# A change to a kernel

A Trainium2 kernel in raw Bass for eight cores. Each change is traced through the code before it is run; then its result is given, and at the end why.

## The inputs

From the reference program:

~~~python
kernel_name = 'mk_prb_d1_jaxref_2048_5a4065'
def setup_inputs(seed: int = 0):
    np.random.seed(seed)
    _w = jnp.asarray
    def _L0_attn_setup():
        import jax, jax.numpy as jnp
        import numpy as np
        NUM_HEADS = 16
        LN_EPS = 1e-05
        def _rope(x):
            S, D = (x.shape[-2], x.shape[-1])
            rot = D // 2
            inv_freq = 1.0 / 10000.0 ** (jnp.arange(0, rot, 2, dtype=jnp.float32) / rot)
            ang = jnp.arange(S, dtype=jnp.float32)[:, None] * inv_freq[None, :]
            ang = jnp.repeat(ang, 2, axis=-1)
            cos, sin = (jnp.cos(ang), jnp.sin(ang))
            xr, xp = (x[..., :rot], x[..., rot:])
            x1, x2 = (xr[..., 0::2], xr[..., 1::2])
            rot_half = jnp.stack((-x2, x1), axis=-1).reshape(xr.shape)
            xr = xr * cos + rot_half * sin
            return jnp.concatenate([xr, xp], axis=-1)
        key = jax.random.key(seed)
        k1, k2, k3 = jax.random.split(key, 3)
        B, S, D = (4, 2048, 2048)
        X = jax.random.normal(k1, (B, S, D), dtype=jnp.float32)
        ln_w = jnp.ones((D,), dtype=jnp.float32)
        ln_b = jnp.zeros((D,), dtype=jnp.float32)
        W_in = jax.random.normal(k2, (D, 3 * D), dtype=jnp.float32) * 0.02
        W_out = jax.random.normal(k3, (D, D), dtype=jnp.float32) * 0.02
        return {'X': X, 'ln_w': ln_w, 'ln_b': ln_b, 'W_in': W_in, 'W_out': W_out}
    _L0_attn_in = _L0_attn_setup()
    def _L0_ffn_setup():
        import jax, jax.numpy as jnp
        import numpy as np
        ZERO_POINT = 128.0
        def _dequant(wq, scale):
            return (wq.astype(jnp.float32) - ZERO_POINT) * scale[:, None]
        key = jax.random.key(seed)
        ks = jax.random.split(key, 7)
        H, I = (2048, 8192)
        B, S = (2, 2048)
        hidden_state = jax.random.normal(ks[0], (B, S, H), dtype=jnp.float32)
        gate_w = jax.random.randint(ks[1], (I, H), 0, 256, dtype=jnp.int32)
        up_w = jax.random.randint(ks[2], (I, H), 0, 256, dtype=jnp.int32)
        down_w = jax.random.randint(ks[3], (H, I), 0, 256, dtype=jnp.int32)
        gate_scale = jax.random.uniform(ks[4], (I,), dtype=jnp.float32) * 0.02
        up_scale = jax.random.uniform(ks[5], (I,), dtype=jnp.float32) * 0.02
        down_scale = jax.random.uniform(ks[6], (H,), dtype=jnp.float32) * 0.02
        return {'hidden_state': hidden_state, 'gate_w': gate_w, 'gate_scale': gate_scale, 'up_w': up_w, 'up_scale': up_scale, 'down_w': down_w, 'down_scale': down_scale}
    _L0_ffn_in = _L0_ffn_setup()
    _d = {
        "L0_attn_X": _L0_attn_in["X"],
        "L0_attn_ln_w": _L0_attn_in["ln_w"],
        "L0_attn_ln_b": _L0_attn_in["ln_b"],
        "L0_attn_W_in": _L0_attn_in["W_in"],
        "L0_attn_W_out": _L0_attn_in["W_out"],
        "L0_ffn_gate_w": _L0_ffn_in["gate_w"],
        "L0_ffn_gate_scale": _L0_ffn_in["gate_scale"],
        "L0_ffn_up_w": _L0_ffn_in["up_w"],
        "L0_ffn_up_scale": _L0_ffn_in["up_scale"],
        "L0_ffn_down_w": _L0_ffn_in["down_w"],
        "L0_ffn_down_scale": _L0_ffn_in["down_scale"],
    }
    _x0 = _d["L0_attn_X"]
    _d["L0_attn_X"] = jax.random.normal(jax.random.fold_in(jax.random.key(seed), 1), (4, 2048, 2048), dtype=_x0.dtype)
    del _x0
    return _d
~~~

## The kernel

This version passes the check below. Parts that the changes do not touch are left out, as marked.

~~~python
import math
from contextlib import ExitStack
import numpy as np
import ml_dtypes
import concourse.bass as bass
import concourse.mybir as mybir
from concourse.bass_utils import run_bass_kernel_spmd
F32 = mybir.dt.float32
BF16 = mybir.dt.bfloat16
AF = mybir.ActivationFunctionType
ALU = mybir.AluOpType
AX = mybir.AxisListType
BF = ml_dtypes.bfloat16
B, S, D, NH, DH, II = 4, 2048, 2048, 16, 128, 8192
ND = D // 128
NT = S // 128
NTO = 8
NI = II // 128
SCALE = 1.0 / math.sqrt(DH)
EPS = 1e-5
INV_D = 1.0 / D
def tiles_of(p):
    if p:
        return ([(k + x, t) for k, n in (("Q", 2), ("K", 4)) for t in range(n) for x in "RP"]
                + [("V", t) for t in range(16)])
    out = []
    for t in range(4):
        if t < 2:
            out += [("QR", t), ("QP", t)]
        out += [("KR", t), ("KP", t)] + [("V", 4 * t + i) for i in range(4)]
    return out
TILES = [tiles_of(p) for p in range(8)]
PLACE = [{t: i for i, t in enumerate(ts)} for ts in TILES]
TURNS = [[t for t in ts if t[0][1:] == "R"] for ts in TILES]
SQUARES = [("Q", 0, 0), ("Q", 1, 0), ("K", 0, 0), ("K", 1, 0), ("K", 0, 1), ("K", 1, 1)]
def plan_of(p):
    work = []
    for i, (kind, t) in enumerate(TILES[p]):
        work += [(0.5 if kind == "V" else 1.0, ("mm", i, c)) for c in range(ND)]
        if kind[1:] == "P":
            work.append((1.0, ("turn", i // 2)))
    total, done, steps = sum(w for w, _ in work), 0.0, [[] for _ in range(64)]
    for w, item in work:
        steps[min(63, int(64 * done / total))].append(item)
        done += w
    for j in range(12):
        steps[44 + 2 * (j // 2)].append(("norm", j))
    return steps
PLAN = [None] + [plan_of(p) for p in range(1, 8)]
BATCHES = [[0], [1], [2], [3], [4, 5, 6, 7], [8, 9, 10, 11], [12, 13, 14, 15]]
class Program:
    def __init__(self, nc, st):
        self.nc = nc
        d = {}
        def din(name, shape, dtype):
            d[name] = nc.dram_tensor(name, shape, dtype, kind="ExternalInput").ap()
        din("xb", [S, D], F32)
        din("wip", [24, 128, 4096], F32)
        din("wop", [4, 128, 8192], F32)
        din("gbp", [32, 128, 4096], BF16)
        din("ubp", [32, 128, 4096], BF16)
# ... lines 62 to 71 left out
        d["out"] = nc.dram_tensor("out", [NTO * 128, D], F32, kind="ExternalOutput").ap()
        d["xns"] = nc.dram_tensor("xns", [128, ND, 1024], BF16, kind="Internal").ap()
        d["ctxs"] = nc.dram_tensor("ctxs", [NH, 128, 1024], BF16, kind="Internal").ap()
        self.d = d
        def at(name, shape, dtype, offset):
            return nc.alloc_sbuf_tensor_at(name, shape, dtype, offset=offset)
# ... lines 78 to 80 left out
        self.ones_bb = at("ones_bb", [128, 128], BF16, c + 512)
# ... lines 82 to 103 left out
        self.mx = at("mx", [128, 2, 6], F32, c + 5568)
# ... lines 105 to 122 left out
        self.rs = at("rs", [128, 512], F32, 214784)
        self.sqb = at("sqb", [128, 1024], BF16, 216832)
        self.ctx = [at(f"ctx{i}", [128, 2 * 1024], BF16, 218880 + 4096 * i) for i in range(2)]
        xt_at = [a + 32768, a + 40960, a + 49152, a + 57344, 177920, 186112, 194304, 112384,
                 a + 49152, a + 57344, 177920, 186112, 194304, 112384, 136960, 218880]
        self.xt = [at(f"xt{t}", [128, D], F32, o) for t, o in enumerate(xt_at)]
        self.xnst = [at("xnst0", [128, 8, 512], BF16, 136960), at("xnst1", [128, 8, 512], BF16, 218880)]
        self.bt = [at(f"bt{i}", [128, 128], F32, 202496 + 512 * i) for i in range(4)]
        self.ri = at("ri", [128, 512], F32, 206592)
        self.ctxf = at("ctxf", [128, NH * 1024], BF16, a)
        self.wob = [at(f"wob{i}", [128, 8192], BF16, a + 32768 + 16384 * i) for i in range(2)]
        self.wof = [at(f"wof{i}", [128, 512], F32, 218880 + 2048 * i) for i in range(4)]
        self.acc = at("out_acc", [128, NTO * D], F32, 87808)
        self.hfm = at("hfm", [128, NI * 512], BF16, a)
        self.xnfm = at("xnfm", [128, ND * 1024], BF16, 153344)
        self.wstage = at("wstage", [128, 16384], BF16, 186112)
        self.sgp = at("sgp", [128, 512], F32, 218880)
        self.sup = at("sup", [128, 512], F32, 220928)
# ... lines 141 to 145 left out
        self.bank = [nc.alloc_psum_tensor(f"bank{i}", [128, 512], F32) for i in range(8)]
# ... lines 147 to 151 left out
        self.ptu = b[6]
        self.pmi = b[7]
        self.po = b[0:2]
        self.pg, self.pu, self.pd = b[0:2], b[2:4], b[0:4]
        self.phs, self.sst = b[4], b[6]
        sem = lambda name: st.enter_context(nc.semaphore(name))
# ... lines 158 to 172 left out
        self.s_ri = sem("s_ri")
# ... lines 174 to 179 left out
        self.s_pj = sem("s_pj")
        self.s_ev = sem("s_ev")
        self.s_tu = sem("s_tu")
        self.s_ta = sem("s_ta")
        self.s_ts = sem("s_ts")
        self.s_ro = sem("s_ro")
        self.s_sq = sem("s_sq")
        self.s_nm = sem("s_nm")
        self.s_nr = sem("s_nr")
        self.s_bi = sem("s_bi")
        self.s_ms = sem("s_ms")
# ... lines 191 to 194 left out
        self.s_dn = sem("s_dn")
        self.s_rc = sem("s_rc")
        self.s_cx = sem("s_cx")
        self.s_cd = [sem(f"s_cd{i}") for i in range(2)]
        self.s_cl = sem("s_cl")
        self.s_wol = [sem(f"s_wol{i}") for i in range(4)]
        self.s_woc = sem("s_woc")
        self.s_po = sem("s_po")
        self.s_poe = sem("s_poe")
        self.s_xl = sem("s_xl")
        self.s_ds = [sem(f"s_ds{i}") for i in range(2)]
        self.s_r1p = sem("s_r1p")
        self.s_lg = [sem(f"s_lg{i}") for i in range(2)]
        self.s_lu = [sem(f"s_lu{i}") for i in range(2)]
        self.s_ld = [sem(f"s_ld{i}") for i in range(2)]
        self.s_g = sem("s_g")
# ... lines 211 to 226 left out
    def evicted(self, p, tile):
        return 28 * p + PLACE[p][tile] + 1
    def turned(self, p, tile):
        return 6 * p + TURNS[p].index(tile) + 1
    def sync(self, e):
# ... lines 232 to 254 left out
        e.wait_ge(self.s_xd[1], 32)
        self.load_x(e, 15)
        self.load_w(e, 3)
        self.load_w(e, 4)
        for i, (name, dst) in enumerate([("gscp", self.gsc), ("uscp", self.usc)]):
            e.dma_start(out=dst[:, :], in_=d[name][:, :]).then_inc(self.s_const[6 + i], 16)
        for g in range(8):
            if g < 7:
                self.load_w(e, 3 * (g + 1) + 2)
            if g:
                self.spill_ctx(e, 2 * g - 1)
            if g < 6:
                self.load_w(e, 3 * (g + 2))
            if g < 7:
                self.spill_ctx(e, 2 * g)
            if g < 6:
                self.load_w(e, 3 * (g + 2) + 1)
        for q in range(2):
            e.wait_ge(self.s_cd[q], 16 * 7)
        e.wait_ge(self.s_pj, 28 * 8)
        for n in range(4):
            self.load_wo(e, n)
        for h in range(14):
            e.dma_start(out=self.ctxf[:, h * 1024:(h + 1) * 1024], in_=d["ctxs"][h, :, :]).then_inc(self.s_cl, 16)
        for n in range(4, 32):
            self.load_wo(e, n)
        e.wait_ge(self.s_cx, 32)
        for q in range(2):
            e.dma_start(out=self.xnfm[:, q * 8192:(q + 1) * 8192], in_=d["xns"][:, 8 * q:8 * q + 8, :]
                        ).then_inc(self.s_xl, 16)
        for n in range(32, 48):
            self.load_wo(e, n)
        for i in range(2):
            self.load_gu(e, 0, i)
        for n in range(48, 64):
            self.load_wo(e, n)
        e.wait_ge(self.s_woc, 64)
        for tg in range(2):
            for fg in range(2):
# ... lines 294 to 311 left out
    def load_x(self, e, t):
        e.dma_start(out=self.xt[t][:, :], in_=self.d["xb"][t * 128:(t + 1) * 128, :]).then_inc(self.s_ldx[t], 16)
    def load_w(self, e, j):
        for q in range(8):
            n = 8 * j + q
            if n >= 4:
                e.wait_ge(self.s_wc, n - 3)
            e.dma_start(out=self.wf32[n % 4][:, :], in_=self.d["wip"][j, :, q * 512:(q + 1) * 512]
                        ).then_inc(self.s_wl[n % 4], 16)
    def spill_x(self, e, k):
        for q in range(2):
            e.wait_ge(self.s_tn, 16 * k + 8 * q + 8)
            e.dma_start(out=self.d["xns"][:, 8 * q:8 * q + 8, k * 512:(k + 1) * 512], in_=self.xnst[q][:, :, :]
                        ).then_inc(self.s_xd[q], 16)
    def spill_ctx(self, e, h):
        e.wait_ge(self.s_cx, 2 * h + 2)
        e.dma_start(out=self.d["ctxs"][h, :, :], in_=self.ctx[h // 2 % 2][:, (h % 2) * 1024:(h % 2 + 1) * 1024]
                    ).then_inc(self.s_cd[h % 2], 16)
    def load_wo(self, e, n):
        if n >= 4:
            e.wait_ge(self.s_woc, n - 3)
        e.dma_start(out=self.wof[n % 4][:, :], in_=self.d["wop"][n // 16, :, (n % 16) * 512:(n % 16 + 1) * 512]
                    ).then_inc(self.s_wol[n % 4], 16)
    def load_gu(self, e, tg, i):
        n, par = tg * 32 + i, i % 2
        if i < 2:
            if tg:
                e.wait_ge(self.s_dp, tg * 16)
        else:
            e.wait_ge(self.s_u, (n - 2) * 2 + 2)
        e.dma_start(out=self.gb2[par], in_=self.d["gbp"][i, :, :]).then_inc(self.s_lg[par], 16)
        e.dma_start(out=self.ub2[par], in_=self.d["ubp"][i, :, :]).then_inc(self.s_lu[par], 16)
    def load_ds(self, e, tg, fg):
        e.dma_start(out=self.dsc[fg % 2][:, :], in_=self.d["dsp"][fg, :, :]).then_inc(self.s_ds[fg % 2], 16)
    def tensor(self, e):
        self.first_tensor(e)
        self.attn_tensor(e)
        self.out_tensor(e)
        self.ffn_tensor(e)
    def first_tensor(self, e):
        e.wait_ge(self.s_const[2], 16)
        e.wait_ge(self.s_vconst, 4)
        for k in range(4):
            if k < 2:
                e.wait_ge(self.s_bt, 4 * k + 4)
                if k:
                    e.wait_ge(self.s_ri, k)
                for i in range(4):
                    m = e.transpose(self.pmi[:, i * 128:(i + 1) * 128], self.bt[i][:, :], self.idf[:, :])
# ... lines 361 to 391 left out
    def proj_tensor(self, e, p, i, c):
        kind, t = TILES[p][i]
        n = 28 * p + i
        if c == 0 and n >= 2:
            e.wait_ge(self.s_ev, n - 1)
        if kind == "V":
            m = e.matmul(self.pj[n % 2][:, 0:256],
                         self.xn2[t // 4][:, c * 512 + (t % 4) * 128:c * 512 + (t % 4) * 128 + 128],
                         self.wbf[2][:, c * 256:c * 256 + 256], start=(c == 0), stop=(c == ND - 1))
        else:
            half = 128 if kind[1] == "P" else 0
            m = e.matmul(self.pj[n % 2][:, :],
                         self.wbf[0 if kind[0] == "Q" else 1][:, c * 256 + half:c * 256 + half + 128],
                         self.xn2[t][:, c * 512:c * 512 + 512], start=(c == 0), stop=(c == ND - 1))
        if c == ND - 1:
            m.then_inc(self.s_pj, 1)
    def turn_tensor(self, e, p, r):
        n = 6 * p + r
        e.wait_ge(self.s_ev, self.evicted(p, TURNS[p][r]))
        if p == 0 and r == 0:
            e.wait_ge(self.s_const[3], 16)
        if n:
            e.wait_ge(self.s_ts, n)
        e.matmul(self.ptu[:, :], self.pm[:, :], self.rraw[n % 2][:, :], start=True, stop=True
                 ).then_inc(self.s_tu, 1)
    def norm_tensor(self, e, p, j):
        e.wait_ge(self.s_sq, 6 * p + j // 2 + 1)
        if 12 * p + j:
            e.wait_ge(self.s_nr, 12 * p + j)
        if p and j in (0, 10):
            e.wait_ge(self.s_rc, 4 * (p - 1) + (2 if j == 0 else 3))
        if p == 0 and j == 0:
            e.wait_ge(self.s_ri, 2)
        e.matmul(self.pmi[:, :], self.ones_bb[:, :], self.sqb[:, (j % 2) * 512:(j % 2) * 512 + 512],
                 start=True, stop=True).then_inc(self.s_nm, 1)
    def attn_tensor(self, e):
        for n in range(64 * 8):
            g, s = n // 64, n % 64
            hh, qg, kb = s // 32, s // 16 % 2, s % 16
            if s == 0:
                e.wait_ge(self.s_ro, 6 * g + 6)
                e.wait_ge(self.s_ev, max(self.evicted(g, ("QP", 1)), self.evicted(g, ("KP", 3))))
            if n >= 2:
                e.wait_ge(self.s_ex, n - 1)
            else:
                e.wait_ge(self.s_te, 64)
            e.matmul(self.psc[n % 2][:, :], self.k2[g % 2][:, hh * 2048 + kb * 128:hh * 2048 + (kb + 1) * 128],
                     self.q2[g % 2][:, hh * 1024 + qg * 512:hh * 1024 + qg * 512 + 512],
                     start=True, stop=True).then_inc(self.s_ms, 1)
            if g < 7:
                p = g + 1
                for what in PLAN[p][s]:
                    if what[0] == "mm":
                        i, c = what[1:]
                        if c == 0 and TILES[p][i] == ("QR", 0):
                            e.wait_ge(self.s_wc, 24 * p + 8)
                        if c == 0 and TILES[p][i] == ("KR", 0):
                            e.wait_ge(self.s_wc, 24 * p + 16)
                        if c == 0 and TILES[p][i] == ("V", 0):
                            e.wait_ge(self.s_wc, 24 * p + 24)
                        self.proj_tensor(e, p, i, c)
                    elif what[0] == "turn":
                        self.turn_tensor(e, p, what[1])
                    else:
                        self.norm_tensor(e, p, what[1])
            if n >= 2:
                self.context_tensor(e, n - 2)
            if kb == 5 and n >= 16:
                self.den_tensor(e, n // 16 - 1)
        self.context_tensor(e, 510)
        self.context_tensor(e, 511)
    def context_tensor(self, e, m):
        g, u, kb = m // 64, m // 16, m % 16
        hh = m % 64 // 32
        e.wait_ge(self.s_ex, m + 1)
        if m % 64 < 16:
            e.wait_ge(self.s_ev, self.evicted(g, ("V", kb)))
        if kb == 0 and u >= 2:
            e.wait_ge(self.s_cx, u - 1)
        e.matmul(self.pcx[u % 2][:, :], self.v2[g % 2][:, kb * 256 + hh * 128:kb * 256 + (hh + 1) * 128],
                 self.ebig[:, kb * 512:kb * 512 + 512], start=(kb == 0), stop=(kb == 15)).then_inc(self.s_av, 1)
    def den_tensor(self, e, u):
        e.wait_ge(self.s_es, u + 1)
        if u:
            e.wait_ge(self.s_rc, u)
        p = u // 4 + 1
        e.wait_ge(self.s_nr, 12 * p + (0, 0, 10, 12)[u % 4] if p < 8 else 12 * 8)
        e.matmul(self.pmi[:, :], self.ones_f[:, :], self.es[u % 2][:, :], start=True, stop=True
                 ).then_inc(self.s_dn, 1)
    def out_tensor(self, e):
        e.wait_ge(self.s_ev, 28 * 8)
        e.wait_ge(self.s_cl, 16 * 14)
        e.wait_ge(self.s_woc, 16)
        for h in range(14):
            self.outproj(e, 0, h)
        self.den_tensor(e, 31)
        for h in range(14):
            self.outproj(e, 1, h)
        e.wait_ge(self.s_cx, 32)
        for n in (0, 1):
            for h in (14, 15):
                self.outproj(e, n, h)
        for n in range(2, 32):
            if n % 8 == 0:
                e.wait_ge(self.s_woc, 2 * n + 16)
            e.wait_ge(self.s_poe, n - 1)
            for h in range(NH):
                self.outproj(e, n, h)
    def outproj(self, e, n, h):
        fg, tb = n // NTO, n % NTO
        m = e.matmul(self.po[n % 2][:, :], self.ctxf[:, h * 1024 + tb * 128:h * 1024 + (tb + 1) * 128],
                     self.wob[fg % 2][:, h * 512:(h + 1) * 512], start=(h == 0), stop=(h == NH - 1))
        if h == NH - 1:
            m.then_inc(self.s_po, 1)
    def ffn_tensor(self, e):
        e.wait_ge(self.s_poe, 32)
        for tg in range(2):
            for ic in range(NI):
                isc, i2, sl = ic // 2, ic % 2, ic % 2
                n, par = tg * NI + ic, isc % 2
                for gate in (True, False):
                    wsem = self.s_lg[par] if gate else self.s_lu[par]
                    if i2 == 0:
                        e.wait_ge(wsem, 16 * (tg * 16 + isc // 2 + 1))
                    if ic >= 2:
                        e.wait_ge(self.s_sg if gate else self.s_su, n - 1)
                    elif tg:
                        e.wait_ge(self.s_tv, 16 * tg)
                    src = self.gb2[par] if gate else self.ub2[par]
                    dst = self.pg[sl] if gate else self.pu[sl]
                    for c in range(ND):
                        m = e.matmul(dst[:, :], src[:, c * 256 + i2 * 128:c * 256 + i2 * 128 + 128],
                                     self.xnfm[:, c * 1024 + tg * 512:c * 1024 + tg * 512 + 512],
                                     start=(c == 0), stop=(c == ND - 1))
                    m.then_inc(self.s_g if gate else self.s_u, 1)
                    if gate and ic >= 2:
                        self.hsum_tensor(e, tg, ic - 2)
            self.hsum_tensor(e, tg, NI - 2)
            self.hsum_tensor(e, tg, NI - 1)
            for fg in range(4):
                for pc in range(4):
                    m16, par = fg * 4 + pc, pc % 2
                    e.wait_ge(self.s_ld[par], 16 * (tg * 8 + m16 // 2 + 1))
                    if m16 == 0:
                        e.wait_ge(self.s_h, tg * NI + NI)
                        e.wait_ge(self.s_he, tg + 1)
                        e.wait_ge(self.s_sg, tg * NI + NI)
                        e.wait_ge(self.s_su, tg * NI + NI)
                    for tb in range(4):
                        if pc == 0 and fg:
                            e.wait_ge(self.s_tv, tg * 16 + (fg - 1) * 4 + tb + 1)
                        for i in range(16):
                            m = e.matmul(self.pd[tb][:, :],
                                         self.hfm[:, (pc * 16 + i) * 512 + tb * 128:(pc * 16 + i) * 512 + tb * 128 + 128],
                                         self.dw2[par][:, i * 512:(i + 1) * 512],
                                         start=(pc == 0 and i == 0), stop=False)
                        if tb == 3:
                            m.then_inc(self.s_dp, 1)
                        if pc == 3:
                            e.matmul(self.pd[tb][:, :], self.hsr[0:1, tb * 128:(tb + 1) * 128],
                                     self.n128[0:1, :], start=False, stop=True).then_inc(self.s_dt, 1)
    def hsum_tensor(self, e, tg, ic):
        e.wait_ge(self.s_h, tg * NI + ic + 1)
        if ic == 0 and tg:
            e.wait_ge(self.s_he, tg)
        e.matmul(self.phs[:, :], self.ones_bb[:, :], self.hfm[:, ic * 512:(ic + 1) * 512],
                 start=(ic == 0), stop=(ic == NI - 1)).then_inc(self.s_hs, 1)
    def vmark(self, inst):
        inst.then_inc(self.s_vself, 1)
        self.nv += 1
    def vector(self, e):
        for dst, val in ((self.ones_bb, 1.0), (self.ones_f, 1.0), (self.n128, -128.0), (self.eps_c, EPS)):
            e.memset(dst[:, :], val).then_inc(self.s_vconst, 1)
        self.first_vector(e)
        self.attn_vector(e)
        self.ffn_vector(e)
# ... lines 568 to 616 left out
    def rows_vector(self, e, k):
        e.wait_ge(self.s_ri, k + 1)
        for c in range(ND):
            n = 16 * k + c
            if k and c % 8 == 0:
                e.wait_ge(self.s_xd[c // 8], 16)
            e.wait_ge(self.s_te, n + 1)
            e.tensor_mul(self.xnst[c // 8][:, c % 8, :], self.pst[n % 4][:, :], self.ri[:, :]
                         ).then_inc(self.s_tn, 1)
    def turn_vector(self, e, p, r):
        kind, t = TURNS[p][r]
        n = 6 * p + r
        e.wait_ge(self.s_tu, n + 1)
        if n:
            e.wait_ge(self.s_ro, n)
        else:
            e.wait_ge(self.s_const[5], 16)
        e.tensor_mul(self.rs[:, :], self.ptu[:, :], self.sin[:, t * 512:(t + 1) * 512]).then_inc(self.s_ts, 1)
        dst, size = (self.q2[p % 2], 1024) if kind[0] == "Q" else (self.k2[p % 2], 2048)
        e.wait_ge(self.s_ta, n + 1)
        e.wait_ge(self.s_ts, n + 1)
        for h in range(2):
            m = e.tensor_add(dst[64 * h:64 * h + 64, h * size + t * 512:h * size + t * 512 + 512],
                             self.ra[n % 2][64 * h:64 * h + 64, :], self.rs[64 * h:64 * h + 64, :])
        m.then_inc(self.s_ro, 1)
    def norm_vector(self, e, p, j):
        kind, h, half = SQUARES[j // 2]
        o = (0 if kind == "Q" else 2 + 2 * half) + j % 2
        e.wait_ge(self.s_nm, 12 * p + j + 1)
        e.reduce_max(self.mx[:, h, o:o + 1], self.pmi[:, :], axis=AX.X).then_inc(self.s_nr, 1)
    def bound_vector(self, e, p):
        e.wait_ge(self.s_nr, 12 * p + 12)
        self.vmark(e.reduce_max(self.qm[:, :], self.mx[:, :, 0:2], axis=AX.X))
        self.vmark(e.reduce_max(self.km[:, :], self.mx[:, :, 2:6], axis=AX.X))
        e.wait_ge(self.s_vself, self.nv)
        self.vmark(e.tensor_add(self.qm[:, :], self.qm[:, :], self.km[:, :]))
        e.wait_ge(self.s_vself, self.nv)
        if p >= 2:
            e.wait_ge(self.s_ex, 64 * (p - 1))
        e.tensor_scalar(self.biasc[p % 2][:, :], self.qm[:, :], -0.5 * SCALE, None, ALU.mult).then_inc(self.s_bi, 1)
    def attn_vector(self, e):
        for n in range(64 * 8):
            g, s, u, kb = n // 64, n % 64, n // 16, n % 16
            if kb == 0 and u:
                self.sum_vector(e, u - 1, 2)
            if kb == 8:
                self.sum_vector(e, u, 0)
            if kb == 12:
                self.sum_vector(e, u, 1)
            if kb == 6 and u:
                self.scale_vector(e, u - 1)
            if g < 7:
                for what in PLAN[g + 1][s]:
                    if what[0] == "turn":
                        self.turn_vector(e, g + 1, what[1])
                    if what[0] == "norm":
                        self.norm_vector(e, g + 1, what[1])
                if s == 55:
                    self.bound_vector(e, g + 1)
        self.sum_vector(e, 31, 2)
        self.scale_vector(e, 31)
    def sum_vector(self, e, u, part):
        t, eb = self.tsum, self.ebig
        if part == 0:
            e.wait_ge(self.s_ex, 16 * u + 8)
            if u:
                e.wait_ge(self.s_es, u)
            e.tensor_add(t[:, :], eb[:, 0:2048], eb[:, 2048:4096]).then_inc(self.s_sm, 1)
            return
        o = 2048 + 2048 * part
        e.wait_ge(self.s_ex, 16 * u + 8 + 4 * part)
        e.wait_ge(self.s_sm, 3 * u + part)
        e.tensor_add(t[:, :], t[:, :], eb[:, o:o + 2048]).then_inc(self.s_sm, 1)
        if part == 2:
            e.wait_ge(self.s_sm, 3 * u + 3)
            self.vmark(e.tensor_add(t[:, 0:1024], t[:, 0:1024], t[:, 1024:2048]))
            e.wait_ge(self.s_vself, self.nv)
            if u >= 2:
                e.wait_ge(self.s_dn, u - 1)
            e.tensor_add(self.es[u % 2][:, :], t[:, 0:512], t[:, 512:1024]).then_inc(self.s_es, 1)
    def scale_vector(self, e, u):
        g, h, qg = u // 4, u // 2, u % 2
        e.wait_ge(self.s_dn, u + 1)
        if u:
            e.wait_ge(self.s_cx, u)
        e.reciprocal(self.rb[:, :], self.pmi[:, :]).then_inc(self.s_rc, 1)
        e.wait_ge(self.s_rc, u + 1)
        e.wait_ge(self.s_av, 16 * u + 16)
        if g < 7:
            if g >= 2:
                e.wait_ge(self.s_cd[h % 2], 16 * (g - 1))
            dst, o = self.ctx[g % 2], h % 2 * 1024 + qg * 512
        else:
            dst, o = self.ctxf, h * 1024 + qg * 512
        e.tensor_mul(dst[:, o:o + 512], self.pcx[u % 2][:, :], self.rb[:, :]).then_inc(self.s_cx, 1)
# ... lines 712 to 744 left out
    def amark(self, inst):
        inst.then_inc(self.s_aself, 1)
        self.na += 1
    def scalar(self, e):
        self.first_scalar(e)
        self.attn_scalar(e)
        self.out_scalar(e)
        self.ffn_scalar(e)
    def first_scalar(self, e):
# ... lines 754 to 761 left out
        for k in range(4):
            if k < 2:
                e.wait_ge(self.s_bT, k + 1)
                if k:
                    e.wait_ge(self.s_tn, 16 * k)
                e.activation(self.ri[:, :], self.pmi[:, :], AF.Copy).then_inc(self.s_ri, 1)
            for c in range(ND):
                n = 16 * k + c
# ... lines 770 to 782 left out
    def stats_scalar(self, e, b):
        ts = BATCHES[b]
        lo, hi = ts[0], ts[-1] + 1
        e.wait_ge(self.s_mv, hi)
        self.amark(e.activation(self.lnv[:, lo:hi], self.mv[:, lo:hi, 1], AF.Ln, bias=self.eps_c[:, :]))
        e.wait_ge(self.s_aself, self.na)
        e.activation(self.rstd[:, lo:hi], self.lnv[:, lo:hi], AF.Exp, scale=-0.5).then_inc(self.s_rs, 1)
        e.wait_ge(self.s_v1, b + 1)
        self.amark(e.activation(self.ln2[:, lo:hi], self.v1[:, lo:hi], AF.Ln, bias=self.eps_c[:, :]))
        e.wait_ge(self.s_aself, self.na)
        e.activation(self.ir2[:, lo:hi], self.ln2[:, lo:hi], AF.Exp, scale=0.5)
        e.activation(self.r2[:, lo:hi], self.ln2[:, lo:hi], AF.Exp, scale=-0.5).then_inc(self.s_r2, 1)
    def evict_scalar(self, e, p, i):
        kind, t = TILES[p][i]
        n = 28 * p + i
        src = self.pj[n % 2]
        e.wait_ge(self.s_pj, n + 1)
        if kind == "V":
            if p >= 2:
                e.wait_ge(self.s_av, 64 * (p - 1))
            e.activation(self.v2[p % 2][:, t * 256:(t + 1) * 256], src[:, 0:256], AF.Copy).then_inc(self.s_ev, 1)
        elif kind[1] == "R":
            r = 6 * p + TURNS[p].index((kind, t))
            if r >= 2:
                e.wait_ge(self.s_tu, r - 1)
                e.wait_ge(self.s_ta, r - 1)
            e.activation(self.rraw[r % 2][:, :], src[:, :], AF.Copy).then_inc(self.s_ev, 1)
        else:
            dst, size = (self.q2[p % 2], 1024) if kind[0] == "Q" else (self.k2[p % 2], 2048)
            e.activation(dst[0:64, size + t * 512:size + t * 512 + 512], src[0:64, :], AF.Copy)
            e.activation(dst[64:128, t * 512:t * 512 + 512], src[64:128, :], AF.Copy).then_inc(self.s_ev, 1)
    def square_scalar(self, e, p, j):
        kind, h, half = SQUARES[j]
        if 6 * p + j:
            e.wait_ge(self.s_nm, 12 * p + 2 * j)
        e.wait_ge(self.s_ro, self.turned(p, (kind + "R", 2 * half + 1)))
        e.wait_ge(self.s_ev, self.evicted(p, (kind + "P", 2 * half + 1)))
        if kind == "Q":
            src = self.q2[p % 2][:, h * 1024:(h + 1) * 1024]
        else:
            src = self.k2[p % 2][:, h * 2048 + half * 1024:h * 2048 + half * 1024 + 1024]
        e.activation(self.sqb[:, :], src, AF.Square).then_inc(self.s_sq, 1)
    def attn_scalar(self, e):
        for n in range(64 * 8):
            g, s, u, kb = n // 64, n % 64, n // 16, n % 16
            hh = s // 32
            e.wait_ge(self.s_ms, n + 1)
            if s == 0:
                e.wait_ge(self.s_bi, g + 1)
            if u:
                e.wait_ge(self.s_av, n - 15)
                if kb in (0, 8, 12):
                    e.wait_ge(self.s_sm, 3 * (u - 1) + {0: 1, 8: 2, 12: 3}[kb])
            e.activation(self.ebig[:, kb * 512:kb * 512 + 512], self.psc[n % 2][:, :], AF.Exp,
                         bias=self.biasc[g % 2][:, hh:hh + 1], scale=SCALE).then_inc(self.s_ex, 1)
            if g < 7:
                for what in PLAN[g + 1][s]:
                    if what[0] == "mm" and what[2] == ND - 1:
                        self.evict_scalar(e, g + 1, what[1])
                if s in (43, 45, 47, 49, 51, 53):
                    self.square_scalar(e, g + 1, (s - 43) // 2)
    def out_scalar(self, e):
        for n in range(32):
            fg, tb = n // NTO, n % NTO
            e.wait_ge(self.s_po, n + 1)
            e.activation(self.acc[:, tb * D + fg * 512:tb * D + fg * 512 + 512], self.po[n % 2][:, :], AF.Copy
                         ).then_inc(self.s_poe, 1)
    def ffn_scalar(self, e):
        d = self.d
        for tg in range(2):
            for ic in range(NI):
                n, sl = tg * NI + ic, ic % 2
                e.wait_ge(self.s_g, n + 1)
                if ic:
                    e.wait_ge(self.s_h, n)
                elif tg == 0:
                    e.wait_ge(self.s_woc, 64)
                elif tg:
                    e.wait_ge(self.s_ga, 16 * tg)
                e.activation(self.sgp[:, :], self.pg[sl][:, :], AF.Silu, scale=self.gsc[:, ic:ic + 1]
                             ).then_inc(self.s_sg, 1)
                e.wait_ge(self.s_u, n + 1)
                e.activation(self.sup[:, :], self.pu[sl][:, :], AF.Identity, scale=self.usc[:, ic:ic + 1]
                             ).then_inc(self.s_su, 1)
            for fg in range(4):
                for t4 in range(4):
                    n, t = tg * 16 + fg * 4 + t4, tg * 4 + t4
                    if n:
                        e.wait_ge(self.s_ax, n)
                    e.dma_start(out=self.xst[:, :], in_=d["xb"][t * 128:(t + 1) * 128, fg * 512:(fg + 1) * 512]
                                ).then_inc(self.s_xs, 16)
                    e.wait_ge(self.s_ad, n + 1)
                    e.dma_start(out=d["out"][t * 128:(t + 1) * 128, fg * 512:(fg + 1) * 512],
                                in_=self.acc[:, t * D + fg * 512:t * D + fg * 512 + 512]).then_inc(self.s_st, 16)
    def gpsimd(self, e):
        self.cast_pool(e, 0)
# ... lines 879 to 891 left out
        for g in range(7):
            p = g + 1
            for s in range(64):
                for what in PLAN[p][s]:
                    if what[0] == "turn":
                        self.turn_pool(e, p, what[1])
                if s < 16 and s % 2:
                    self.cast_part(e, 3 * p + 2, s // 2)
                if p < 7 and 16 <= s < 32 and s % 2:
                    self.cast_part(e, 3 * p + 3, (s - 16) // 2)
                if p < 7 and 40 <= s < 56 and s % 2:
                    self.cast_part(e, 3 * p + 4, (s - 40) // 2)
        e.wait_ge(self.s_pj, 28 * 8)
        for n in range(64):
            e.wait_ge(self.s_wol[n % 4], 16 * (n // 4 + 1))
            if n >= 32 and n % 16 == 0:
                e.wait_ge(self.s_po, 8 * (n // 16 - 1))
            e.tensor_copy(self.wob[n // 16 % 2][:, (n % 16) * 512:(n % 16 + 1) * 512], self.wof[n % 4][:, :]
                          ).then_inc(self.s_woc, 1)
        for tg in range(2):
            for ic in range(NI):
                n = tg * NI + ic
                e.wait_ge(self.s_su, n + 1)
                if ic == 0:
                    if tg:
                        e.wait_ge(self.s_dt, 16 * tg)
                    else:
                        e.wait_ge(self.s_po, 32)
                e.tensor_mul(self.hfm[:, ic * 512:(ic + 1) * 512], self.sgp[:, :], self.sup[:, :]
                             ).then_inc(self.s_h, 1)
            for fg in range(4):
                for tb in range(4):
                    n, t = tg * 16 + fg * 4 + tb, tg * 4 + tb
                    a = self.acc[:, t * D + fg * 512:t * D + fg * 512 + 512]
                    e.wait_ge(self.s_tv, n + 1)
                    e.tensor_add(a, a, self.sgp[:, :]).then_inc(self.s_ga, 1)
    def cast_pool(self, e, j):
        for q in range(8):
            self.cast_part(e, j, q)
    def cast_part(self, e, j, q):
        p, w, n = j // 3, j % 3, 8 * j + q
        e.wait_ge(self.s_wl[n % 4], 16 * (n // 4 + 1))
        if q == 0 and p:
            e.wait_ge(self.s_pj, self.evicted(p - 1, (("QP", 1), ("KP", 3), ("V", 15))[w]))
        e.tensor_copy(self.wbf[w][:, q * 512:(q + 1) * 512], self.wf32[n % 4][:, :]).then_inc(self.s_wc, 1)
    def rows_pool(self, e, k):
        e.wait_ge(self.s_sc, 4 + k)
        for t in range(4 * k, 4 * k + 4):
            e.tensor_scalar(self.xt[t][:, :], self.xt[t][:, :], self.sc[:, t:t + 1], self.nm[:, t:t + 1],
                            ALU.mult, ALU.add).then_inc(self.s_xhp, 1)
    def turn_pool(self, e, p, r):
        kind, t = TURNS[p][r]
        n = 6 * p + r
        e.wait_ge(self.s_ev, self.evicted(p, (kind, t)))
        if n == 0:
            e.wait_ge(self.s_const[4], 16)
        if n >= 2:
            e.wait_ge(self.s_ro, n - 1)
        e.tensor_mul(self.ra[n % 2][:, :], self.rraw[n % 2][:, :], self.cos[:, t * 512:(t + 1) * 512]
                     ).then_inc(self.s_ta, 1)
def build_program():
    nc = bass.Bass("TRN2", target_bir_lowering=False)
    with ExitStack() as st:
        p = Program(nc, st)
        with nc.Block() as blk:
            blk.sync(p.sync)
            blk.tensor(p.tensor)
            blk.vector(p.vector)
            blk.scalar(p.scalar)
            blk.gpsimd(p.gpsimd)
    return nc
def host_prep(inputs):
    X = np.asarray(inputs["L0_attn_X"], dtype=np.float32)
# ... lines 965 to 982 left out
    wop = np.empty((4, 128, 8192), np.float32)
    for fg in range(4):
        blk = W_out[:, fg * 512:(fg + 1) * 512]
        wop[fg] = blk.reshape(16, 128, 512).transpose(1, 0, 2).reshape(128, 8192)
    def pack_gu(wq):
        a = wq.astype(np.float32).astype(BF)
        a = a.reshape(32, 256, 16, 128)
        return np.ascontiguousarray(a.transpose(0, 3, 2, 1)).reshape(32, 128, 4096)
# ... lines 991 to 1025 left out
def kernel(**inputs):
    in_maps = host_prep(inputs)
    nc = build_program()
    res = run_bass_kernel_spmd(nc, in_maps, core_ids=list(range(8)))
    Y = np.empty((B, S, D), np.float32)
    for c in range(8):
        b, qh = c // 2, c % 2
        off = qh * 1024
        Y[b, off:off + 1024, :] = res.results[c]["out"]
    return Y
~~~

## The check

Each version is built for the chip and then run in the instruction-level simulator with its race detector on. The run must end, and the outputs must be finite and agree with the reference within bounds. A version can fail by a data race, a semaphore race, a deadlock, NaN or inf, wrong values, a read of memory that it has not written, or a refusal by the build. The simulator fills memory that was never written with NaN and refuses most reads of bytes that still belong to an earlier tile.

## Change 1, to the kernel above

~~~diff
--- before.py
+++ after.py
@@ -33,6 +33,10 @@
 PLACE = [{t: i for i, t in enumerate(ts)} for ts in TILES]
 TURNS = [[t for t in ts if t[0][1:] == "R"] for ts in TILES]
 SQUARES = [("Q", 0, 0), ("Q", 1, 0), ("K", 0, 0), ("K", 1, 0), ("K", 0, 1), ("K", 1, 1)]
+SQUARE_STEP = [20, 29, 39, 43, 47, 52]
+NORM_STEP = [25, 28, 31, 35, 41, 42, 45, 46, 50, 51, 55, 58]
+NORM_TURN = [False] * 4 + [True, False] * 3 + [True, True]
+DEN_STEP = [5] * 7 + [7]
 def plan_of(p):
     work = []
     for i, (kind, t) in enumerate(TILES[p]):
@@ -44,9 +48,14 @@
         steps[min(63, int(64 * done / total))].append(item)
         done += w
     for j in range(12):
-        steps[44 + 2 * (j // 2)].append(("norm", j))
+        steps[NORM_STEP[j]].append(("norm", j))
     return steps
 PLAN = [None] + [plan_of(p) for p in range(1, 8)]
+EARLY = [0, 1, 2, 4, 5, 7]
+FILL = [[] for _ in range(64)]
+for _i in range(len(EARLY) * 14):
+    FILL[24 + _i * 40 // (len(EARLY) * 14)].append((_i // 14, _i % 14))
+LATE = [8, 9] + EARLY + [3, 6] + list(range(10, 32))
 BATCHES = [[0], [1], [2], [3], [4, 5, 6, 7], [8, 9, 10, 11], [12, 13, 14, 15]]
 class Program:
     def __init__(self, nc, st):
@@ -131,7 +140,8 @@
         self.ri = at("ri", [128, 512], F32, 206592)
         self.ctxf = at("ctxf", [128, NH * 1024], BF16, a)
         self.wob = [at(f"wob{i}", [128, 8192], BF16, a + 32768 + 16384 * i) for i in range(2)]
-        self.wof = [at(f"wof{i}", [128, 512], F32, 218880 + 2048 * i) for i in range(4)]
+        self.wof = [[at(f"wof{w}{i}", [128, 512], F32, o + 2048 * i) for i in range(4)]
+                    for w, o in enumerate((208640, 218880))]
         self.acc = at("out_acc", [128, NTO * D], F32, 87808)
         self.hfm = at("hfm", [128, NI * 512], BF16, a)
         self.xnfm = at("xnfm", [128, ND * 1024], BF16, 153344)
@@ -201,6 +211,9 @@
         self.s_woc = sem("s_woc")
         self.s_po = sem("s_po")
         self.s_poe = sem("s_poe")
+        self.s_pf = sem("s_pf")
+        self.s_pp = sem("s_pp")
+        self.s_poa = sem("s_poa")
         self.s_xl = sem("s_xl")
         self.s_ds = [sem(f"s_ds{i}") for i in range(2)]
         self.s_r1p = sem("s_r1p")
@@ -258,25 +271,30 @@
         self.load_w(e, 4)
         for i, (name, dst) in enumerate([("gscp", self.gsc), ("uscp", self.usc)]):
             e.dma_start(out=dst[:, :], in_=d[name][:, :]).then_inc(self.s_const[6 + i], 16)
-        for g in range(8):
-            if g < 7:
-                self.load_w(e, 3 * (g + 1) + 2)
+        for g in range(7):
+            self.load_w(e, 3 * (g + 1) + 2)
             if g:
                 self.spill_ctx(e, 2 * g - 1)
             if g < 6:
                 self.load_w(e, 3 * (g + 2))
-            if g < 7:
-                self.spill_ctx(e, 2 * g)
+            self.spill_ctx(e, 2 * g)
             if g < 6:
                 self.load_w(e, 3 * (g + 2) + 1)
+        e.wait_ge(self.s_ro, 6 * 8)
+        e.wait_ge(self.s_pj, 28 * 8)
+        for n in range(8):
+            self.load_wo(e, n)
+        for q in range(2):
+            e.wait_ge(self.s_cd[q], 16 * 6)
+        for h in range(12):
+            self.load_ctx(e, h)
+        self.spill_ctx(e, 13)
+        for n in range(8, 16):
+            self.load_wo(e, n)
         for q in range(2):
             e.wait_ge(self.s_cd[q], 16 * 7)
-        e.wait_ge(self.s_pj, 28 * 8)
-        for n in range(4):
-            self.load_wo(e, n)
-        for h in range(14):
-            e.dma_start(out=self.ctxf[:, h * 1024:(h + 1) * 1024], in_=d["ctxs"][h, :, :]).then_inc(self.s_cl, 16)
-        for n in range(4, 32):
+            self.load_ctx(e, 12 + q)
+        for n in range(16, 32):
             self.load_wo(e, n)
         e.wait_ge(self.s_cx, 32)
         for q in range(2):
@@ -327,10 +345,12 @@
         e.wait_ge(self.s_cx, 2 * h + 2)
         e.dma_start(out=self.d["ctxs"][h, :, :], in_=self.ctx[h // 2 % 2][:, (h % 2) * 1024:(h % 2 + 1) * 1024]
                     ).then_inc(self.s_cd[h % 2], 16)
+    def load_ctx(self, e, h):
+        e.dma_start(out=self.ctxf[:, h * 1024:(h + 1) * 1024], in_=self.d["ctxs"][h, :, :]).then_inc(self.s_cl, 16)
     def load_wo(self, e, n):
         if n >= 4:
             e.wait_ge(self.s_woc, n - 3)
-        e.dma_start(out=self.wof[n % 4][:, :], in_=self.d["wop"][n // 16, :, (n % 16) * 512:(n % 16 + 1) * 512]
+        e.dma_start(out=self.wof[n >= 16][n % 4][:, :], in_=self.d["wop"][n // 16, :, (n % 16) * 512:(n % 16 + 1) * 512]
                     ).then_inc(self.s_wol[n % 4], 16)
     def load_gu(self, e, tg, i):
         n, par = tg * 32 + i, i % 2
@@ -412,18 +432,30 @@
             e.wait_ge(self.s_const[3], 16)
         if n:
             e.wait_ge(self.s_ts, n)
+        if p and r == 0:
+            e.wait_ge(self.s_nr, 12 * p)
         e.matmul(self.ptu[:, :], self.pm[:, :], self.rraw[n % 2][:, :], start=True, stop=True
                  ).then_inc(self.s_tu, 1)
     def norm_tensor(self, e, p, j):
         e.wait_ge(self.s_sq, 6 * p + j // 2 + 1)
-        if 12 * p + j:
-            e.wait_ge(self.s_nr, 12 * p + j)
-        if p and j in (0, 10):
-            e.wait_ge(self.s_rc, 4 * (p - 1) + (2 if j == 0 else 3))
-        if p == 0 and j == 0:
-            e.wait_ge(self.s_ri, 2)
-        e.matmul(self.pmi[:, :], self.ones_bb[:, :], self.sqb[:, (j % 2) * 512:(j % 2) * 512 + 512],
+        if p == 0:
+            if j:
+                e.wait_ge(self.s_nr, j)
+            else:
+                e.wait_ge(self.s_ri, 2)
+        elif NORM_TURN[j]:
+            if j == 4:
+                e.wait_ge(self.s_ts, 6 * p + 6)
+            else:
+                e.wait_ge(self.s_nr, 12 * p + (j if j == 11 else j - 1))
+        elif j in (0, 5):
+            e.wait_ge(self.s_rc, 4 * (p - 1) + (1 if j == 0 else 2))
+        else:
+            e.wait_ge(self.s_nr, 12 * p + (j if j < 4 else j - 1))
+        e.matmul(self.nbank(p, j)[:, :], self.ones_bb[:, :], self.sqb[:, (j % 2) * 512:(j % 2) * 512 + 512],
                  start=True, stop=True).then_inc(self.s_nm, 1)
+    def nbank(self, p, j):
+        return self.ptu if p and NORM_TURN[j] else self.pmi
     def attn_tensor(self, e):
         for n in range(64 * 8):
             g, s = n // 64, n % 64
@@ -454,9 +486,12 @@
                         self.turn_tensor(e, p, what[1])
                     else:
                         self.norm_tensor(e, p, what[1])
+            else:
+                for k, h in FILL[s]:
+                    self.early_tensor(e, k, h)
             if n >= 2:
                 self.context_tensor(e, n - 2)
-            if kb == 5 and n >= 16:
+            if kb == DEN_STEP[g] and n >= 16:
                 self.den_tensor(e, n // 16 - 1)
         self.context_tensor(e, 510)
         self.context_tensor(e, 511)
@@ -475,36 +510,58 @@
         if u:
             e.wait_ge(self.s_rc, u)
         p = u // 4 + 1
-        e.wait_ge(self.s_nr, 12 * p + (0, 0, 10, 12)[u % 4] if p < 8 else 12 * 8)
+        if u == 0:
+            e.wait_ge(self.s_nr, 12)
+        elif p < 8 and u % 4 in (1, 2):
+            e.wait_ge(self.s_nr, 12 * p + (4 if u % 4 == 1 else 10))
         e.matmul(self.pmi[:, :], self.ones_f[:, :], self.es[u % 2][:, :], start=True, stop=True
                  ).then_inc(self.s_dn, 1)
+    def early_tensor(self, e, k, h):
+        if h == 0:
+            if k == 0:
+                e.wait_ge(self.s_ev, 28 * 8)
+                e.wait_ge(self.s_cl, 16 * 14)
+                e.wait_ge(self.s_woc, 16)
+            if k >= 2:
+                e.wait_ge(self.s_pp, k - 1)
+        tb = EARLY[k]
+        m = e.matmul(self.po[k % 2][:, :], self.ctxf[:, h * 1024 + tb * 128:h * 1024 + (tb + 1) * 128],
+                     self.wob[0][:, h * 512:(h + 1) * 512], start=(h == 0), stop=(h == 13))
+        if h == 13:
+            m.then_inc(self.s_pf, 1)
     def out_tensor(self, e):
-        e.wait_ge(self.s_ev, 28 * 8)
-        e.wait_ge(self.s_cl, 16 * 14)
-        e.wait_ge(self.s_woc, 16)
+        e.wait_ge(self.s_woc, 32)
+        e.wait_ge(self.s_pp, 5)
         for h in range(14):
-            self.outproj(e, 0, h)
+            self.outproj(e, 0, h, 0)
         self.den_tensor(e, 31)
+        e.wait_ge(self.s_pp, 6)
         for h in range(14):
-            self.outproj(e, 1, h)
+            self.outproj(e, 1, h, 0)
         e.wait_ge(self.s_cx, 32)
-        for n in (0, 1):
+        for i in (0, 1):
             for h in (14, 15):
-                self.outproj(e, n, h)
-        for n in range(2, 32):
-            if n % 8 == 0:
-                e.wait_ge(self.s_woc, 2 * n + 16)
-            e.wait_ge(self.s_poe, n - 1)
-            for h in range(NH):
-                self.outproj(e, n, h)
-    def outproj(self, e, n, h):
-        fg, tb = n // NTO, n % NTO
-        m = e.matmul(self.po[n % 2][:, :], self.ctxf[:, h * 1024 + tb * 128:h * 1024 + (tb + 1) * 128],
-                     self.wob[fg % 2][:, h * 512:(h + 1) * 512], start=(h == 0), stop=(h == NH - 1))
+                self.outproj(e, i, h, 0)
+        for i in range(2, 32):
+            if i in (16, 24):
+                e.wait_ge(self.s_woc, 2 * i + 16)
+            if i < 4:
+                e.wait_ge(self.s_poe, i - 1)
+            elif i < 10:
+                e.wait_ge(self.s_poa, i - 3)
+            else:
+                e.wait_ge(self.s_poe, i - 7)
+            first = 14 if i < 8 else 0
+            for h in range(first, NH):
+                self.outproj(e, i, h, first)
+    def outproj(self, e, i, h, first):
+        fg, tb = LATE[i] // NTO, LATE[i] % NTO
+        m = e.matmul(self.po[i % 2][:, :], self.ctxf[:, h * 1024 + tb * 128:h * 1024 + (tb + 1) * 128],
+                     self.wob[fg % 2][:, h * 512:(h + 1) * 512], start=(h == first), stop=(h == NH - 1))
         if h == NH - 1:
             m.then_inc(self.s_po, 1)
     def ffn_tensor(self, e):
-        e.wait_ge(self.s_poe, 32)
+        e.wait_ge(self.s_poe, 26)
         for tg in range(2):
             for ic in range(NI):
                 isc, i2, sl = ic // 2, ic % 2, ic % 2
@@ -643,7 +700,7 @@
         kind, h, half = SQUARES[j // 2]
         o = (0 if kind == "Q" else 2 + 2 * half) + j % 2
         e.wait_ge(self.s_nm, 12 * p + j + 1)
-        e.reduce_max(self.mx[:, h, o:o + 1], self.pmi[:, :], axis=AX.X).then_inc(self.s_nr, 1)
+        e.reduce_max(self.mx[:, h, o:o + 1], self.nbank(p, j)[:, :], axis=AX.X).then_inc(self.s_nr, 1)
     def bound_vector(self, e, p):
         e.wait_ge(self.s_nr, 12 * p + 12)
         self.vmark(e.reduce_max(self.qm[:, :], self.mx[:, :, 0:2], axis=AX.X))
@@ -659,22 +716,26 @@
             g, s, u, kb = n // 64, n % 64, n // 16, n % 16
             if kb == 0 and u:
                 self.sum_vector(e, u - 1, 2)
+            if kb == DEN_STEP[g] + (g < 7) and u:
+                self.scale_vector(e, u - 1)
             if kb == 8:
                 self.sum_vector(e, u, 0)
             if kb == 12:
                 self.sum_vector(e, u, 1)
-            if kb == 6 and u:
-                self.scale_vector(e, u - 1)
             if g < 7:
                 for what in PLAN[g + 1][s]:
                     if what[0] == "turn":
                         self.turn_vector(e, g + 1, what[1])
                     if what[0] == "norm":
                         self.norm_vector(e, g + 1, what[1])
-                if s == 55:
+                if s == NORM_STEP[11]:
                     self.bound_vector(e, g + 1)
         self.sum_vector(e, 31, 2)
         self.scale_vector(e, 31)
+        for k in range(len(EARLY)):
+            e.wait_ge(self.s_po, k + 3)
+            a = self.acc[:, EARLY[k] * D:EARLY[k] * D + 512]
+            e.tensor_add(a, a, self.po[k % 2][:, :]).then_inc(self.s_poa, 1)
     def sum_vector(self, e, u, part):
         t, eb = self.tsum, self.ebig
         if part == 0:
@@ -839,13 +900,19 @@
                 for what in PLAN[g + 1][s]:
                     if what[0] == "mm" and what[2] == ND - 1:
                         self.evict_scalar(e, g + 1, what[1])
-                if s in (43, 45, 47, 49, 51, 53):
-                    self.square_scalar(e, g + 1, (s - 43) // 2)
+                if s in SQUARE_STEP:
+                    self.square_scalar(e, g + 1, SQUARE_STEP.index(s))
+            else:
+                for k, h in FILL[s]:
+                    if h == 13:
+                        e.wait_ge(self.s_pf, k + 1)
+                        e.activation(self.acc[:, EARLY[k] * D:EARLY[k] * D + 512], self.po[k % 2][:, :], AF.Copy
+                                     ).then_inc(self.s_pp, 1)
     def out_scalar(self, e):
-        for n in range(32):
-            fg, tb = n // NTO, n % NTO
-            e.wait_ge(self.s_po, n + 1)
-            e.activation(self.acc[:, tb * D + fg * 512:tb * D + fg * 512 + 512], self.po[n % 2][:, :], AF.Copy
+        for i in [0, 1] + list(range(8, 32)):
+            fg, tb = LATE[i] // NTO, LATE[i] % NTO
+            e.wait_ge(self.s_po, i + 1)
+            e.activation(self.acc[:, tb * D + fg * 512:tb * D + fg * 512 + 512], self.po[i % 2][:, :], AF.Copy
                          ).then_inc(self.s_poe, 1)
     def ffn_scalar(self, e):
         d = self.d
@@ -902,12 +969,12 @@
                 if p < 7 and 40 <= s < 56 and s % 2:
                     self.cast_part(e, 3 * p + 4, (s - 40) // 2)
         e.wait_ge(self.s_pj, 28 * 8)
-        for n in range(64):
-            e.wait_ge(self.s_wol[n % 4], 16 * (n // 4 + 1))
-            if n >= 32 and n % 16 == 0:
-                e.wait_ge(self.s_po, 8 * (n // 16 - 1))
-            e.tensor_copy(self.wob[n // 16 % 2][:, (n % 16) * 512:(n % 16 + 1) * 512], self.wof[n % 4][:, :]
-                          ).then_inc(self.s_woc, 1)
+        for n in range(32):
+            self.cast_out(e, n)
+        for n in range(32, 64):
+            if n % 16 == 0:
+                e.wait_ge(self.s_po, 10 if n == 32 else 16)
+            self.cast_out(e, n)
         for tg in range(2):
             for ic in range(NI):
                 n = tg * NI + ic
@@ -925,6 +992,10 @@
                     a = self.acc[:, t * D + fg * 512:t * D + fg * 512 + 512]
                     e.wait_ge(self.s_tv, n + 1)
                     e.tensor_add(a, a, self.sgp[:, :]).then_inc(self.s_ga, 1)
+    def cast_out(self, e, n):
+        e.wait_ge(self.s_wol[n % 4], 16 * (n // 4 + 1))
+        e.tensor_copy(self.wob[n // 16 % 2][:, (n % 16) * 512:(n % 16 + 1) * 512], self.wof[n >= 16][n % 4][:, :]
+                      ).then_inc(self.s_woc, 1)
     def cast_pool(self, e, j):
         for q in range(8):
             self.cast_part(e, j, q)
~~~

### Trace

1. Hunks in order.
- New tables SQUARE_STEP, NORM_STEP, NORM_TURN, DEN_STEP; `plan_of` places norms by NORM_STEP; EARLY, FILL, LATE.
- `wof` becomes two sets of four, at 208640 and 218880.
- Semaphores s_pf, s_pp, s_poa.
- `sync`: the g=7 trip goes; wo, ctx and spill loads are reordered; `load_ctx`, `load_wo` index `wof[n >= 16]`.
- `turn_tensor`, `norm_tensor`, `nbank`, `den_tensor`: banks ptu and pmi, new waits.
- `early_tensor`, `out_tensor`, `outproj`: po banks in LATE order.
- FFN waits s_poe 26.
- Vector: norm bank, scale position, bound at s=58, six adds into acc.
- Scalar: square steps, early evictions into acc, new out order.
- Pool: `cast_out`, s_po thresholds 10 and 16.

2. Plan weights for p≥1. Twelve Q/K tiles weigh 16 each, six turns 1, sixteen V tiles 8: total 326. Turn r sits at 64*(33r+32)/326, giving steps 6, 12, 19, 25, 32, 38. Norm 4, the first in ptu, is at 41, after turn 5.

3. Is ptu overwritten while read? Sequence: turns, then j=4, 6, 8, 10, 11. j=4 waits s_ts 6p+6, so all turns are read. j=6 waits s_nr 12p+5 (norms 0..4), j=8 +7, j=10 +9, j=11 +11. The next group's turn 0 waits `self.s_nr, 12 * p`, all norms of p-1. Every reader is covered.

4. pmi order in group g: den(4g-1)@5, den(4g)@21, norms 0..3@25,28,31,35, den(4g+1)@37, norms 5,7,9@42,46,51, den(4g+2)@53. Norm 0 waits s_rc 4g+1, the reciprocal of den(4g). Den(4g+1) waits s_nr 12p+4; norm 5 waits s_rc 4g+2; norms 7 and 9 wait 12p+6 and 12p+8; den(4g+2) waits 12p+10. Den(0) waits s_nr 12. Dens with u%4 of 0 or 3 follow a den, covered by `wait_ge(self.s_rc, u)`. For g=7 only dens remain. Consistent.

5. sqb. Squares at 20, 29, 39, 43, 47, 52 each wait s_nm 12p+2j. Norm pairs are (25,28), (31,35), (41,42), (45,46), (50,51), (55,58), so each square falls after the previous pair and before its own. Sources: QP1 ends at step 12, KP1 at 25, KP3 at 38; squares 0, 2 and 4 come at 20, 39, 47, with s_ro and s_ev waits kept. Does any engine wait on a later step? Norm 5@42 needs the scale at 38, norm 0@25 the scale at 22, square 5 the norm at 51: all earlier. Bound at 58 follows norm 11 in the same vector step and waits 12p+12. No cycle.

6. Den and scale position: g<7, tensor 5 and vector 6; g=7, both 7. Context u=30 starts at n=482 and waits s_cx 29, given by scale(28) at n=471. Fine.

7. Sync tail. The loop ends having spilled h=0..12: seven DMAs on s_cd[0], six on s_cd[1]. The wait on 96 is exact for s_cd[1]. Can h=12's increments help meet 96 on s_cd[0] while h=10 is in flight? By the Trainium skill's DMA page, increments of two DMAs in flight on one semaphore can mix. No wait on `s_cd[0]` makes h=12's issue wait for h=10. Between them lies a whole group of attention, and spill 11 and `load_w` 22 and 23 also intervene. `scale_vector` has the same form already: s_cd[0]≥32 guards h=2 while h=4 may be issued, and the kernel above passes with it. Residual risk, small in the run.

8. Loads of ctxs 12 and 13 follow exact waits of 112. Spill 13 needs s_cx 28, from scale(27) at n=455 (s=7); early matmuls first wait for s_cl 224 at s=24. The wo loads 8..15 need s_woc 5..12, fed by a pool that waits for s_pj 224, all issued in g=6, and on s_wol for wo loads already issued. No cycle.

9. wof[0] occupies 208640..216832; its last slot is exactly `rs` at 214784. s_ro 48 means the last add has read rs and ra, and before it s_tu and s_ta retired the rraw reads. What else lies at 208640..214784 is left out; ri ends at 208640, and 6144 bytes fit bf16 rraw plus fp32 ra. wof[1] overlays ctx at 218880..227072; load 16 comes after both 112 waits. wstage (186112..218880) overlays wof[0], but load_gu is issued after s_woc≥44, past the casts of n<16. Reuse of s_wol[n%4] waits for cast n-4, so one DMA each in flight.

10. Early writes to acc: 87808+8192*tb, 2048 bytes, tb 0,1,2,4,5,7. ctxf and wob (a..a+65536) are gated by s_pj 224. The q2/k2/v2/wbf offsets are left out. tb 3 (112384) and 6 (136960) are skipped: the spots of xt[13] and xnst[0]/xt[14], which the first phase still uses, hence where the odd buffers, live in g=7, would sit. Even buffers and wbf have no reader after g=6; the first early eviction, at s=30, follows through s_pf. Consistent, though not fully printed.

11. Early loop: 84 items, h=13 at steps 30, 36, 43, 50, 56, 63. k=2 starts at 37 and waits s_pp 1, given at 30; k=3 at 44 needs 2, given at 36. Scalar at 63 waits s_pf 6, issued by tensor at 63 after score 511. No cycle. Banks po need s_ev 224, waited at k=0.

12. Out loop: i=0 (LATE 8) waits s_pp 5, i=1 s_pp 6. i=2,3 wait s_poe 1,2. i=4..9 wait s_poa i-3: i=4 needs add 0 of bank 0, i=9 add 5. i=10 waits s_poe 3, the eviction of i=8; i=31 waits 24, the eviction of i=29. Vector add k waits s_po k+3, reads po[k%2], matching i=k+2; its read of acc follows s_pp through tensor. For i=2..7, start is at h=14, so each is a fresh sum of two heads added to fourteen. All 32 outputs occur once.

13. wob: casts 32.. wait s_po 10, i=0..9 holding every fg 0 tile; casts 48.. wait s_po 16, ending fg 1. Tensor needs s_woc 48 at i=16, 64 at i=24. Scalar evictions total 2+24=26, as the FFN waits. s_po still reaches 32. Parts of `ffn_vector` and `sync` are left out; no printed line needs s_poe above 26.

14. The new operands are legal: vector add takes one PSUM and one SBUF input, pool touches SBUF only. The riskiest new access is the early acc write, closed by s_pf behind all g=6 reads and by skipping tb 3 and 6; next is s_cd[0] at 96. No fault follows from the printed lines, so the forecast is that it passes.

Verdict before the run: it passes the check (chance of passing: 85 in 100).

### Result

The version passed the check. It also gave the right result on a Trainium2 chip.

## Why change 1 passed

A near version deadlocked:

~~~text
DeadlockException: Deadlock detected!
simulate(): machine quiescent with 5 timeline(s) still parked — deadlock:
  Core 0: PE waits for DVE, DVE waits for PE.
  Core 0: PE is stuck at I-1686 (EventSemaphore, just before kernel.py:455): s_ts (Sem152) is 5 and must be >= 6. DVE I-15743 (TensorTensor, kernel.py:691) would add 1, but comes 10 instructions after I-15733, where DVE is stuck; 42 more instructions would add to it.
  Core 0: DVE is stuck at I-15733 (EventSemaphore, just before kernel.py:703): s_nm (Sem155) is 4 and must be >= 5. PE I-1687 (Matmult, kernel.py:455) would add 1, but comes 1 instruction after I-1686, where PE is stuck; 91 more instructions would add to it.
[cut]
~~~

From that version to this one:

~~~diff
--- before.py
+++ after.py
@@ -439,5 +439,10 @@
     def norm_tensor(self, e, p, j):
         e.wait_ge(self.s_sq, 6 * p + j // 2 + 1)
-        if NORM_TURN[j]:
+        if p == 0:
+            if j:
+                e.wait_ge(self.s_nr, j)
+            else:
+                e.wait_ge(self.s_ri, 2)
+        elif NORM_TURN[j]:
             if j == 4:
                 e.wait_ge(self.s_ts, 6 * p + 6)
@@ -445,16 +450,11 @@
                 e.wait_ge(self.s_nr, 12 * p + (j if j == 11 else j - 1))
         elif j in (0, 5):
-            if p:
-                e.wait_ge(self.s_rc, 4 * (p - 1) + (1 if j == 0 else 2))
-            elif j == 0:
-                e.wait_ge(self.s_ri, 2)
-            else:
-                e.wait_ge(self.s_nr, 4)
+            e.wait_ge(self.s_rc, 4 * (p - 1) + (1 if j == 0 else 2))
         else:
             e.wait_ge(self.s_nr, 12 * p + (j if j < 4 else j - 1))
-        e.matmul(self.nbank(j)[:, :], self.ones_bb[:, :], self.sqb[:, (j % 2) * 512:(j % 2) * 512 + 512],
+        e.matmul(self.nbank(p, j)[:, :], self.ones_bb[:, :], self.sqb[:, (j % 2) * 512:(j % 2) * 512 + 512],
                  start=True, stop=True).then_inc(self.s_nm, 1)
-    def nbank(self, j):
-        return self.ptu if NORM_TURN[j] else self.pmi
+    def nbank(self, p, j):
+        return self.ptu if p and NORM_TURN[j] else self.pmi
     def attn_tensor(self, e):
         for n in range(64 * 8):
@@ -701,5 +701,5 @@
         o = (0 if kind == "Q" else 2 + 2 * half) + j % 2
         e.wait_ge(self.s_nm, 12 * p + j + 1)
-        e.reduce_max(self.mx[:, h, o:o + 1], self.nbank(j)[:, :], axis=AX.X).then_inc(self.s_nr, 1)
+        e.reduce_max(self.mx[:, h, o:o + 1], self.nbank(p, j)[:, :], axis=AX.X).then_inc(self.s_nr, 1)
     def bound_vector(self, e, p):
         e.wait_ge(self.s_nr, 12 * p + 12)
~~~

The easiest place to break is the shared use of `ptu` by turns and norms. For p≥1, `NORM_STEP` puts norm 4 at step 41 and turn 5 falls at step 38, so the wait `s_ts, 6 * p + 6` can be met. The plan does not govern p=0, whose issue order is in left-out lines.

The near version used `ptu` there too. PE stood before norm 4's matmul with s_ts at 5, needing 6 (6*0+6). DVE stood before norm 4's `reduce_max` with s_nm at 4, needing 5 (12*0+4+1). Its next addition to s_ts comes 10 instructions later. Hence in group 0 norm 4 precedes turn 5 on DVE, and each engine waits for the other.

The passing version has `if p == 0:` with `wait_ge(self.s_nr, j)` or `s_ri` 2, and `nbank` returns `ptu` only `if p and NORM_TURN[j]`. For p=0 this gives exactly the old waits and bank, since the old `12 * p + j` is j there. The handover stays closed: den 0 waits s_nr 12, which retires every group 0 norm from `pmi`. The deciding rule is in the code: a wait must not need an increment that its own reader's engine makes later. The message shows it broken.

The trace in hindsight. The forecast was right. Steps 2 to 5 decided the bank sharing for p≥1: turns at 6, 12, 19, 25, 32, 38 and norm 4 at 41 recount correctly. The trace never took up p=0, where the near version hung, and never named the `p == 0` branch or the `if p` in `nbank`; its pass rests there on an untested gap. Step 7 closed s_cd[0] at 96 on a like wait in `scale_vector`, an inference about the checker; the pass shows only that nothing was reported in that run. Step 9 guessed what lies at 208640 to 214784 and step 10 guessed where the odd buffers sit; the pass shows only that the check reported no fault there, not what the left-out lines hold.

To carry over. When a change lets two uses share a PSUM bank under a new issue plan, check the new wait also in the first group, which is issued outside that plan. See that the awaited increment comes before the consumer's wait on its own engine.
